# A change to a kernel

A Trainium2 kernel in raw Bass. Each change is traced through the code before it is run; then its result is given, and at the end why.

## The kernel

This version passes the check below. Parts that the changes do not touch are left out, as marked.

~~~python
import numpy as np
import concourse.bass as bass
from concourse import mybir
from concourse.alu_op_type import AluOpType as ALU
from contextlib import ExitStack
# ... lines 6 to 11 stand in the diff
AX = mybir.AxisListType
P = 128
E_DIM = 512
TILES = 4
SEQ = TILES * P
HEADS = 8
DH = E_DIM // HEADS
PAIRS = HEADS // 2
CH = E_DIM // P
VW = DH + 1
NEXP = 8
FDIM = int(E_DIM * 4 * (2.0 / 3.0))
FCH = -(-FDIM // P)
FLAST = FDIM - (FCH - 1) * P
# ... lines 26 to 28 left out
QD = 32
# ... lines 30 to 32 left out
XBUF = 5
VBUF = 2
CRING = 3
class Line:
    def __init__(self, sem):
        self.sem, self.n = sem, 0
    def inc(self, instruction, by=1):
        instruction.then_inc(self.sem, by)
        self.n += by
        return self.n
class Chain:
    def __init__(self, eng, sem):
        self.eng, self.line = eng, Line(sem)
    def __call__(self, instruction):
        self.eng.wait_ge(self.line.sem, self.line.inc(instruction))
def spread(ap, axis, n):
    ap = ap.unsqueeze(axis)
    return ap.to_broadcast([n if i == axis else s for i, s in enumerate(ap.shape)])
def newton_rsqrt(step, eng, y, v, t):
    step(eng.scalar_tensor_tensor(out=t, in0=v, scalar=-0.5, in1=y, op0=ALU.mult, op1=ALU.mult))
    step(eng.tensor_tensor(t, t, y, ALU.mult))
    step(eng.scalar_tensor_tensor(out=y, in0=t, scalar=1.5, in1=y, op0=ALU.add, op1=ALU.mult))
def attention(nc, io, NB, dram, sm_all, tg, consts):
# ... lines 56 to 59 left out
    ident, identb, ones = consts["ident"], consts["identb"], consts["ones"]
    with ExitStack() as ctx:
        def sb(name, shape, dt=FP32):
            return ctx.enter_context(nc.sbuf_tensor(name, shape, dt))
        def pb(name, shape, dt=FP32):
            return ctx.enter_context(nc.psum_tensor(name, shape, dt))
        def sem(name):
            return ctx.enter_context(nc.semaphore(name))
# ... lines 68 to 75 left out
        C = sb("C", [P, CRING * 2, SEQ])
        qw = sb("qw", [P, 2, SEQ - P])
        uv = sb("uv", [P, TILES - 1, HEADS, VW])
        S = sb("S", [P, TILES - 1, PAIRS, VW])
# ... lines 80 to 83 left out
        low = sb("low", [P, P]); cs = sb("cs", [P, P]); rise = sb("rise", [P, P]); fall = sb("fall", [P, P])
        wt = sb("wt", [P, P]); nr = sb("nr", [P, P])
        ends = sb("ends", [P, 2, TILES]); prior = sb("prior", [P, 2, TILES]); steps = sb("steps", [P, 2, HEADS])
# ... lines 87 to 101 left out
        EX = pb("EX", [P, 2, SEQ])
        QK = pb("QK", [P, 2, SEQ])
        A = pb("A", [P, 2, TILES, P])
# ... lines 105 to 107 left out
        s = {n: sem("a_" + n) for n in names}
        s_xl = [sem(f"a_xl{i}") for i in range(XBUF)]
        s_xst = [sem(f"a_xst{i}") for i in range(XBUF)]
        s_cd = [sem(f"a_cd{i}") for i in range(VBUF)]
        s_rows, s_probs = sem("a_rows"), sem("a_probs")
# ... lines 113 to 124 left out
        number, bank, freed, ahead, counts, latest = {}, {}, {}, {}, {"act": 0, "dve": 0}, {}
# ... lines 126 to 163 left out
        with nc.Block() as block:
# ... lines 165 to 253 left out
                    pool.wait_ge(tg["sem"], tg["ready"])
# ... lines 255 to 449 left out
                pe.wait_ge(consts["sem"], consts["ready"])
# ... lines 451 to 542 left out
                def product(b, p):
                    g = PAIRS * b + p
                    pe.wait_ge(s["cc"], 2 * g + 2)
                    if p == 0:
                        wait_taken(pe, "st", b, TILES - 2)
                    wait_taken(pe, "qw", b, p)
                    if g:
                        pe.wait_ge(s["an"], g)
                    for j in range(TILES):
                        for par in range(2):
                            for a in range(2):
                                r = slice(DH * a, DH * a + DH)
                                mm = pe.matmul(A[r, par, j, 0:VW], C[:, 2 * (g % CRING) + par, j * P + DH * a:j * P + DH * a + DH],
                                               vc[:, b % 2, j, 2 * p + par, :], start=(j == 0), stop=(j == 0), skip_group_check=True)
                    for j in range(1, TILES):
                        for par in range(2):
                            r = slice(DH * par, DH * par + DH)
                            mm = pe.matmul(A[:, par, j, 0:VW], qw[r, g % 2, (j - 1) * P:j * P], S[r, j - 1, p, :],
                                           start=False, stop=True, skip_group_check=True)
                    mm.then_inc(s["af"], 1)
# ... lines 563 to 633 left out
            def _(dve):
# ... lines 635 to 751 left out
                def gate_peaks(b):
# ... lines 753 to 762 left out
                    for j in range(TILES):
                        rows = slice(QD * j, QD * j + QD)
                        ins = dve.scalar_tensor_tensor(out=peaks[rows, b % 2, j * P:(j + 1) * P], in0=run[rows, :], scalar=incoming[rows, :],
                                                       in1=held[rows, 0, :].bitcast(FP32), op0=ALU.max, op1=ALU.subtract)
                    ins.then_inc(s["xm"], 1)
                def inner_factors(b):
# ... lines 769 to 771 left out
                    for j in range(1, TILES):
                        rows = slice(QD * j, QD * j + QD)
                        dve.tensor_tensor(inner[rows, b % 2, (j - 1) * P:j * P], t[rows, 0:P], held[rows, 1, :].bitcast(FP32), ALU.subtract)
                    dve.tensor_tensor(steps[:, :, :].rearrange("p j h -> p (j h)"), spot[:, :, :].rearrange("p j h -> p (j h)"),
                                      t[:, P - 1:P].to_broadcast([P, 2 * HEADS]), ALU.mult).then_inc(s["td"], 1)
                for i in range(NB + 5):
                    b1, b2, b3, b4, b5 = i - 1, i - 2, i - 3, i - 4, i - 5
# ... lines 779 to 834 left out
class Weights:
    def __init__(self, nc, io, ctx):
        def sb(name, shape, dt):
            return ctx.enter_context(nc.sbuf_tensor(name, shape, dt))
        self.io = io
        self.up = [sb("up_hi", [P, CH, FDIM], FP32R), sb("up_lo", [P, CH, FDIM], FP32R)]
        self.down = [sb("down_hi", [P, FCH, E_DIM], FP32R), sb("down_lo", [P, FCH, E_DIM], FP32R)]
        self.second = sb("down_2nd", [P, E_DIM], FP32R)
        self.raw = sb("w_raw", [P, 2, FDIM + 1], FP32)
        self.loaded = [ctx.enter_context(nc.semaphore(f"w_loaded{n}")) for n in range(2)]
        self.hi_done = ctx.enter_context(nc.semaphore("w_hi_done"))
        self.lo_done = ctx.enter_context(nc.semaphore("w_lo_done"))
        self.laid = ctx.enter_context(nc.semaphore("w_laid"))
        self.pieces = weight_pieces()
    def parts(self, m):
        kind, e, a, b = self.pieces[m]
# ... lines 851 to 859 left out
        for c in range(a, b):
            rows = P if c < FCH - 1 else FLAST
# ... lines 862 to 866 left out
    def load(self, eng, m):
        if m >= 2:
            eng.wait_ge(self.lo_done, m - 1)
        for src, raw, _, _ in self.parts(m):
            eng.dma_start(raw, src).then_inc(self.loaded[m % 2], 16)
    def hi(self, act, m):
        act.wait_ge(*self.due(m))
        for _, raw, hi, _ in self.parts(m):
            ins = act.activation(hi, raw, ACT.Copy)
        ins.then_inc(self.hi_done, 1)
    def lo(self, eng, m):
        eng.wait_ge(self.hi_done, m + 1)
        for _, raw, hi, lo in self.parts(m):
            ins = eng.tensor_tensor(lo, raw, hi.bitcast(FP32), ALU.subtract)
        ins.then_inc(self.lo_done, 1)
    def lay(self, eng, e):
        eng.wait_ge(self.lo_done, self.upto("down", e))
        hi, lo, second = (w.bitcast(FP32) for w in (self.down[0][:, FCH - 1, :], self.down[1][:, FCH - 1, :], self.second[:, :]))
        eng.dma_start(hi[FLAST:P, :], lo[0:SPARE, :]).then_inc(self.laid, 16)
        eng.dma_start(second[0:FLAST, :], hi[0:FLAST, :]).then_inc(self.laid, 16)
# ... lines 887 to 1070 stand in the diff
            return ctx.enter_context(nc.sbuf_tensor(name, shape, dt))
        def sem(name):
            return ctx.enter_context(nc.semaphore("e_" + name))
        xg = sb("xg", [P, 4, XW])
        xT = [sb("xT_hi", [P, CH, BLK], FP32R), sb("xT_lo", [P, CH, BLK], FP32R)]
        mid = [sb("mid_hi", [P, FCH, BLK], FP32R), sb("mid_lo", [P, FCH, BLK], FP32R)]
        z = sb("z", [P, 2, BLK])
        y = sb("y", [P, 4, E_DIM])
# ... lines 1079 to 1092 stand in the diff
            return P if f < FCH - 1 else FLAST
        first_down = weights.upto("down", 0)
        def down_pieces(n):
            e = n // BPE
            return [] if n % BPE or e == 0 else list(range(weights.upto("down", e) - (FCH + 1) // 2, weights.upto("down", e)))
# ... lines 1098 to 1111 stand in the diff
                        sp.wait_ge(s["y"], 4 * BPE * (e - 1))
                    sp.dma_start(bdn[:, e % 2, :], io["bdown"][e].partition_broadcast(P)).then_inc(s_bd[e % 2], 16)
                    while e + 1 < NEXP and m < weights.upto("down", e + 1):
                        weights.load(sp, m)
# ... lines 1116 to 1140 stand in the diff
                    for t in range(4):
                        m = 4 * n + t
                        pool.wait_ge(s["y"], m + 1)
# ... lines 1144 to 1153 stand in the diff
            def _(act):
# ... lines 1155 to 1163 stand in the diff
                    for at, f in enumerate(order):
                        k, r = FCH * n + at, rows_of(f)
                        act.wait_ge(s["up"], k + 1)
                        if k >= 2:
                            act.wait_ge(s["mid"], k - 1)
                        act.activation(z[0:r, k % 2, :], UP[k % 3][0:r, :], ACT.Silu, bias=bup[0:r, e // 2, f:f + 1]).then_inc(s["z"], 1)
                        if more:
                            weights.hi(act, more.pop(0))
                        if at == 1:
                            act.wait_ge(s["hi"], FCH * n + 1)
                            last = [m_[:, FCH - 1, :].bitcast(FP32) for m_ in mid]
                            act.dma_start(last[0][FLAST:P, :], last[0][0:SPARE, :]).then_inc(s["laid"], 16)
                            act.dma_start(last[1][FLAST:LAID, :], last[0][SPARE:FLAST, :]).then_inc(s["laid"], 16)
                        if at == FCH - 3 and n and n % BPE == 0:
                            weights.lay(act, e)
                    more = up_pieces(n)
                    for t in range(4):
                        if n + 1 < NBLK:
                            turn_hi(n + 1, t)
                        if more:
                            weights.hi(act, more.pop(0))
            @block.tensor
            def _(pe):
                def turn(n, c):
                    k = CH * n + c
                    if c == 0:
                        pe.wait_ge(s["rows"], 64 * (n + 1))
                    if k >= 2:
                        pe.wait_ge(s["tlo"], k - 1)
# ... lines 1193 to 1198 stand in the diff
                    e = n // BPE
                    if n % BPE == 0:
                        pe.wait_ge(weights.lo_done, weights.upto("up", e))
                    pe.wait_ge(s["tlo"], CH * (n + 1))
                    for at, f in enumerate(order):
                        k, r = FCH * n + at, rows_of(f)
                        if k >= 3:
                            pe.wait_ge(s["z"], k - 2)
                        first = True
                        for c in range(CH):
                            for wa, xa in ((0, 0), (0, 1), (1, 0)):
                                mm = pe.matmul(UP[k % 3][0:r, :], weights.up[wa][:, c, f * P:f * P + r], xT[xa][:, c, :],
                                               start=first, stop=(c == CH - 1 and wa == 1))
                                first = False
                        mm.then_inc(s["up"], 1)
                    if n % BPE == 0:
                        pe.wait_ge(weights.lo_done, weights.upto("down", e))
                    for t in range(4):
# ... lines 1217 to 1221 left out
                        first = True
                        for f in range(FCH):
# ... lines 1224 to 1226 left out
                            if f < FCH - 1:
                                parts = [(mid[ma][:, f, tt], weights.down[wa][:, f, :]) for ma, wa in ((0, 0), (0, 1), (1, 0))]
                            else:
                                parts = [(mid[0][:, f, tt], weights.down[0][:, f, :]),
                                         (mid[1][0:LAID, f, tt], weights.second[0:LAID, :])]
                                if t == 0:
                                    pe.wait_ge(s["laid"], 32 * (n + 1))
                                    pe.wait_ge(weights.laid, 48 * (e + 1))
# ... lines 1235 to 1240 stand in the diff
                def turn_lo(n, c):
                    k = CH * n + c
                    dve.wait_ge(s["thi"], k + 1)
                    dve.tensor_tensor(xT[1][:, c, :], T[c % 2][:, :], xT[0][:, c, :].bitcast(FP32), ALU.subtract).then_inc(s["tlo"], 1)
                def gate(n):
# ... lines 1246 to 1251 stand in the diff
                for n in range(NBLK):
                    e = n // BPE
                    more = down_pieces(n)
                    for at, f in enumerate(order):
                        k, r = FCH * n + at, rows_of(f)
                        dve.wait_ge(s["z"], k + 1)
                        dve.tensor_copy(mid[0][0:r, f, :], z[0:r, k % 2, :]).then_inc(s["hi"], 1)
                        dve.wait_ge(s["hi"], k + 1)
                        dve.tensor_tensor(mid[1][0:r, f, :], z[0:r, k % 2, :], mid[0][0:r, f, :].bitcast(FP32), ALU.subtract)\
                            .then_inc(s["mid"], 1)
                        if more:
                            weights.lo(dve, more.pop(0))
                    more = up_pieces(n)
                    if n % BPE == 0:
                        dve.wait_ge(s_bd[e % 2], 16 * (e // 2 + 1))
                    for t in range(4):
                        if n + 1 < NBLK:
                            if t == 0:
                                gate(n + 1)
# ... lines 1271 to 1276 stand in the diff
                            dve.wait_ge(s_sc[t], 16 * n)
                        dve.tensor_tensor(y[:, t, :], DN[m % 2][:, :], bdn[:, e % 2, :], ALU.add).then_inc(s["yp"], 1)
                        dve.wait_ge(s["yp"], m + 1)
                        dve.tensor_scalar(y[:, t, :], y[:, t, :], gs[:, n % 2, t:t + 1], None, ALU.mult).then_inc(s["y"], 1)
def program(nc, x, ctx_, g_x, g_f, igw, igb, fgw, fgb, outw, Wr, br, Wup, bup, Wdown, bdown, out):
    NB = x.shape[0]
    NTOK = NB * SEQ
    K = NTOK // NEXP
    io = dict(x=x, ctx=ctx_, igw=igw, igb=igb, fgw=fgw, fgb=fgb, outw=outw, Wr=Wr, br=br,
# ... lines 1286 to 1304 stand in the diff
                step = Chain(pool, s_con)
                step(pool.memset(ident[:, :], 0.0))
                step(pool.memset(ones[:, :], 1.0))
# ... lines 1308 to 1333 stand in the diff
    import concourse.bacc as bacc
    from concourse.bass_utils import run_bass_kernel_spmd
    nc = bacc.Bacc("TRN2", target_bir_lowering=False, num_devices=1)
    arrays, args = {}, []
    for name in _INS:
        a = np.ascontiguousarray(inputs[name])
        arrays[f"in_{name}"] = a
        args.append(nc.dram_tensor(f"in_{name}", a.shape, mybir.dt.from_np(a.dtype), kind="ExternalInput").ap())
    shape = inputs["x"].shape
# ... lines 1343 to 1346 left out
~~~

## The check

Each version is built for the chip and then run in the instruction-level simulator with its race detector on. The run must end, and the outputs must be finite and agree with the reference within bounds. A version can fail by a data race, a semaphore race, a deadlock, NaN or inf, wrong values, a read of memory that it has not written, or a refusal by the build. The simulator fills memory that was never written with NaN and refuses most reads of bytes that still belong to an earlier tile.

## Change 1, to the kernel above

~~~diff
--- before.py
+++ after.py
@@ -6,6 +6,8 @@
 FP32 = mybir.dt.float32
 FP32R = mybir.dt.float32r
 BF16 = mybir.dt.bfloat16
+FP16 = mybir.dt.float16
+U16 = mybir.dt.uint16
 I32 = mybir.dt.int32
 U32 = mybir.dt.uint32
 ACT = mybir.ActivationFunctionType
@@ -887,184 +889,160 @@
         eng.dma_start(second[FLAST:LAID, :], lo[SPARE:FLAST, :]).then_inc(self.laid, 16)
     def upto(self, kind, e):
         return max(m for m, p in enumerate(self.pieces) if p[0] == kind and p[1] <= e) + 1
-def choose(nc, dram, sm_all, slots, weights, consts, NTOK, K):
-    GROUP = P // NEXP
-    SPAN = NTOK // GROUP
-    NT = NTOK // P
-    STEPS = (SPAN - 1).bit_length()
-    VALID = 1 << STEPS
+class Select:
     TOP_BIT = 29
     LOWER = 16
-    U16 = mybir.dt.uint16
-    I16, FP16 = mybir.dt.int16, mybir.dt.float16
-    KC = K // P
-    ident = consts["ident"]
-    with ExitStack() as ctx:
+    HUGE = float(1 << 40)
+    def __init__(self, nc, ctx, sm_all, slots, ident, K):
         def sb(name, shape, dt=FP32):
-            return ctx.enter_context(nc.sbuf_tensor(name, shape, dt))
-        def sem(name):
-            return ctx.enter_context(nc.semaphore("c_" + name))
-        turned = sb("turned", [NT, NEXP, P])
-        V = sb("V", [P, SPAN])
-        hit = sb("hit", [P, SPAN], FP16)
-        over = sb("over", [P, SPAN]); same = sb("same", [P, SPAN]); rank = sb("rank", [P, SPAN])
-        place = sb("place", [P, SPAN])
-        ent = [sb("ent0", [P, SPAN], I16), sb("ent1", [P, SPAN], I16)]
-        moving = sb("moving", [P, SPAN], I16); moved = sb("moved", [P, SPAN], I16)
-        ids = sb("ids", [P, SPAN], I32)
-        count = sb("count", [P, 1], FP16); low = [sb("low0", [P, 1]), sb("low1", [P, 1])]
-        cand = sb("cand", [P, 1]); bit = sb("bit", [P, 1]); low32 = sb("low32", [P, 2], I32)
-        upper = sb("upper", [P, SPAN], I16)
-        lower = sb("lower", [P, SPAN], U16); beyond = sb("beyond", [P, SPAN], U16); key = sb("key", [P, SPAN], U16)
-        same_groups = sb("same_groups", [P, P], FP16)
-        groups32 = sb("groups32", [P, P]); before = sb("before", [P, P])
-        tot = sb("tot", [P, 1]); need = sb("need", [P, 1]); offs = sb("offs", [P, 1]); nq = sb("nq", [P, 1]); wide = sb("wide", [P, P])
-        base = sb("base", [P, P]); jump = sb("jump", [P, P])
-        slot = sb("slot", [P, KC]); home = sb("home", [P, NEXP, KC])
-        begun = sb("begun", [P, NEXP, KC, GROUP]); skip = sb("skip", [P, NEXP, KC, GROUP])
-        pst = ctx.enter_context(nc.psum_tensor("c_pst", [NT, NEXP, P], FP32))
-        pc = ctx.enter_context(nc.psum_tensor("c_pc", [P, 512], FP32))
-        s = {n: sem(n) for n in "turn out saved V pool cnt sum dve tie mm wide bases jump lower list done".split()}
-        halves = V[:, :].bitcast(U16)
-        with nc.Block() as block:
-            @block.sync
-            def _(sp):
-                for m in range(2):
-                    weights.load(sp, m)
-                sp.wait_ge(s["out"], 1)
-                sp.dma_start(dram["gates"].rearrange("e (t p) -> t e p", p=P), turned[:, :, :]).then_inc(s["saved"], 16)
-                sp.wait_ge(s["saved"], 16)
-                sp.dma_start(V[:, :], dram["gates"].rearrange("e (q n) -> (e q) n", q=GROUP)).then_inc(s["V"], 16)
-                for m in range(2, weights.upto("down", 0)):
-                    weights.load(sp, m)
-                sp.wait_ge(s["done"], 1)
-                sp.dma_start(dram["list"].rearrange("(g n) o -> g (n o)", g=P), ids[:, :]).then_inc(s["list"], 16)
-                sp.wait_ge(s["list"], 16)
-            @block.scalar
-            def _(act):
-                first = weights.upto("down", 0)
-                weights.hi(act, 0)
-                weights.hi(act, 1)
-                act.wait_ge(s["V"], 16)
-                act.activation(lower[:, :], halves[:, 0:2 * SPAN:2], ACT.Copy).then_inc(s["lower"], 1)
-                for m in range(2, first):
-                    weights.hi(act, m)
-                weights.lay(act, 0)
-                act.preload_act_table_set("silu_and_others")
-            @block.gpsimd
-            def _(pool):
-                step = Chain(pool, s["pool"])
-                g3 = groups32[:, :].rearrange("k (a b) -> k a b", b=GROUP)
-                step(pool.memset(groups32[:, :], 1.0))
-                step(pool.affine_select(out=g3, in_=g3, compare_op=ALU.is_ge, fill=0.0, base=0,
-                                        pattern=[[-GROUP, NEXP], [0, GROUP]], channel_multiplier=1))
-                step(pool.affine_select(out=g3, in_=g3, compare_op=ALU.is_ge, fill=0.0, base=GROUP - 1,
-                                        pattern=[[GROUP, NEXP], [0, GROUP]], channel_multiplier=-1))
-                step(pool.affine_select(out=before[:, :], in_=groups32[:, :], compare_op=ALU.is_gt, fill=0.0, base=0,
-                                        pattern=[[1, P]], channel_multiplier=-1))
-                step(pool.tensor_copy(same_groups[:, :], groups32[:, :]))
-                step(pool.iota(place[:, :], pattern=[[1, SPAN]], base=0, channel_multiplier=0, allow_small_or_imprecise_dtypes=True))
-                step(pool.iota(slot[:, :], pattern=[[P, KC]], base=0, channel_multiplier=1, allow_small_or_imprecise_dtypes=True))
-                step(pool.iota(home[:, :, :], pattern=[[NTOK, NEXP], [P, KC]], base=0, channel_multiplier=1, allow_small_or_imprecise_dtypes=True))
-                for m in range(weights.upto("down", 0)):
-                    weights.lo(pool, m)
-                pool.wait_ge(s["jump"], 1)
-                b3 = base[:, :].rearrange("p (e q) -> p e q", e=NEXP)
-                j3 = jump[:, :].rearrange("p (e q) -> p e q", e=NEXP)
-                for e in range(NEXP):
-                    ins = pool.tensor_tensor(begun[:, e, :, :], spread(b3[:, e, :], 1, KC), spread(slot[:, :], 2, GROUP), ALU.subtract)
-                step(ins)
-                step(pool.tensor_scalar(begun[:, :, :, :], begun[:, :, :, :], 0.0, None, ALU.is_le))
-                for e in range(NEXP):
-                    ins = pool.tensor_tensor(skip[:, e, :, 0:GROUP - 1], begun[:, e, :, 1:GROUP], spread(j3[:, e, 0:GROUP - 1], 1, KC), ALU.mult)
-                step(ins)
-                step(pool.memset(skip[:, :, :, GROUP - 1:GROUP], 0.0))
-                w = GROUP
-                while w > 1:
-                    w //= 2
-                    step(pool.tensor_tensor(skip[:, :, :, 0:w], skip[:, :, :, 0:w], skip[:, :, :, w:2 * w], ALU.add))
-                step(pool.tensor_tensor(home[:, :, :], skip[:, :, :, 0], home[:, :, :], ALU.add))
-                step(pool.tensor_copy(slots[:, :].rearrange("p (e t) -> p e t", e=NEXP), home[:, :, :]))
-            @block.tensor
-            def _(pe):
-                for e in range(NEXP):
-                    mm = pe.transpose(pst[:, e, :], sm_all[:, :, e], ident[:, :])
-                mm.then_inc(s["turn"], 1)
-                pe.wait_ge(s["pool"], 5)
-                for n in range(TOP_BIT + 1):
-                    pe.wait_ge(s["cnt"], n + 1)
-                    pe.matmul(pc[:, 0:1], same_groups[:, :], count[:, :], start=True, stop=True).then_inc(s["sum"], 1)
-                pe.wait_ge(s["tie"], 1)
-                pe.matmul(pc[:, 0:1], groups32[:, :], tot[:, :], start=True, stop=True).then_inc(s["mm"], 1)
-                pe.wait_ge(s["tie"], 2)
-                pe.matmul(pc[:, 0:1], before[:, :], offs[:, :], start=True, stop=True).then_inc(s["mm"], 1)
-                pe.wait_ge(s["wide"], 1)
-                pe.matmul(pc[:, 0:P], wide[:, :], before[:, :], start=True, stop=True)
-                pe.matmul(pc[:, P:2 * P], wide[:, :], ident[:, :], start=True, stop=True).then_inc(s["bases"], 1)
-            @block.vector
-            def _(dve):
-                step = Chain(dve, s["dve"])
-                dve.wait_ge(s["turn"], 1)
-                dve.tensor_copy(turned[:, :, :], pst[:, :, :]).then_inc(s["out"], 1)
-                dve.wait_ge(s["V"], 16)
-                step(dve.tensor_copy(upper[:, :], halves[:, 1:2 * SPAN:2].bitcast(I16)))
-                rounds = 0
-                for part, bits in enumerate((TOP_BIT - LOWER + 1, LOWER)):
-                    if part:
-                        dve.wait_ge(s["lower"], 1)
-                        step(dve.scalar_tensor_tensor(out=key[:, :], in0=upper[:, :], scalar=low[0][:, :], in1=lower[:, :], op0=ALU.is_equal, op1=ALU.mult))
-                        step(dve.tensor_scalar(beyond[:, :], upper[:, :], low[0][:, :], float((1 << LOWER) - 1), ALU.is_gt, ALU.mult))
-                        step(dve.tensor_tensor(key[:, :], key[:, :], beyond[:, :], ALU.add))
-                    value = low[part]
-                    step(dve.memset(value[:, :], 0.0))
-                    step(dve.memset(cand[:, :], float(1 << (bits - 1))))
-                    for k in range(bits - 1, -1, -1):
-                        dve.tensor_scalar(hit[:, :], (key if part else upper)[:, :], cand[:, :], 0.0, ALU.is_ge, ALU.add, accum_out=count[:, :])\
-                            .then_inc(s["cnt"], 1)
-                        rounds += 1
-                        dve.wait_ge(s["sum"], rounds)
-                        step(dve.tensor_scalar(bit[:, :], pc[:, 0:1], float(K), float(1 << k), ALU.is_ge, ALU.mult))
-                        if k:
-                            step(dve.scalar_tensor_tensor(out=cand[:, :], in0=bit[:, :], scalar=float(1 << (k - 1)), in1=value[:, :], op0=ALU.add, op1=ALU.add))
-                        step(dve.tensor_tensor(value[:, :], value[:, :], bit[:, :], ALU.add))
-                step(dve.tensor_scalar(low32[:, 0:1], low[0][:, :], float(1 << LOWER), None, ALU.mult))
-                step(dve.tensor_copy(low32[:, 1:2], low[1][:, :]))
-                step(dve.tensor_tensor(low32[:, 0:1], low32[:, 0:1], low32[:, 1:2], ALU.bitwise_or))
-                least = low32[:, 0:1].bitcast(FP32)
-                dve.wait_ge(s["pool"], 8)
-                dve.tensor_scalar(over[:, :], V[:, :], least, 0.0, ALU.is_gt, ALU.add, accum_out=tot[:, :]).then_inc(s["tie"], 1)
-                dve.tensor_scalar(same[:, :], V[:, :], least, 0.0, ALU.is_equal, ALU.add, accum_out=offs[:, :])
-                dve.wait_ge(s["mm"], 1)
-                step(dve.tensor_scalar(need[:, :], pc[:, 0:1], -1.0, float(K), ALU.mult, ALU.add))
-                dve.tensor_tensor_scan(rank[:, :], same[:, :], same[:, :], 0.0, ALU.add, ALU.bypass).then_inc(s["tie"], 1)
-                dve.wait_ge(s["mm"], 2)
-                step(dve.tensor_tensor(need[:, :], need[:, :], pc[:, 0:1], ALU.subtract))
-                step(dve.scalar_tensor_tensor(out=same[:, :], in0=rank[:, :], scalar=need[:, :], in1=same[:, :], op0=ALU.is_le, op1=ALU.mult))
-                step(dve.tensor_tensor(over[:, :], over[:, :], same[:, :], ALU.add))
-                step(dve.tensor_tensor_scan(rank[:, :], over[:, :], over[:, :], 0.0, ALU.add, ALU.bypass))
-                step(dve.tensor_copy(nq[:, :], rank[:, SPAN - 1:SPAN]))
-                dve.tensor_scalar(wide[:, :], groups32[:, :], 0.0, nq[:, :], ALU.mult, ALU.add).then_inc(s["wide"], 1)
-                step(dve.tensor_tensor(rank[:, :], place[:, :], rank[:, :], ALU.subtract))
-                step(dve.scalar_tensor_tensor(out=ent[0][:, :], in0=rank[:, :], scalar=float(VALID + 1), in1=over[:, :], op0=ALU.add, op1=ALU.mult))
-                dve.wait_ge(s["bases"], 1)
-                dve.tensor_copy(base[:, :], pc[:, 0:P])
-                dve.tensor_scalar(jump[:, :], pc[:, P:2 * P], -1.0, float(SPAN), ALU.mult, ALU.add).then_inc(s["jump"], 1)
-                for k in range(STEPS):
-                    old, new = ent[k % 2], ent[1 - k % 2]
-                    d = 1 << k
-                    step(dve.tensor_scalar(moving[:, :], old[:, :], d, None, ALU.bitwise_and))
-                    step(dve.scalar_tensor_tensor(out=new[:, :], in0=moving[:, :], scalar=0.0, in1=old[:, :], op0=ALU.is_equal, op1=ALU.mult))
-                    step(dve.tensor_tensor(moved[:, :], old[:, :], new[:, :], ALU.subtract))
-                    step(dve.tensor_tensor(new[:, 0:SPAN - d], new[:, 0:SPAN - d], moved[:, d:SPAN], ALU.add))
-                step(dve.tensor_scalar(moving[:, :], ent[STEPS % 2][:, :], VALID - 1, None, ALU.bitwise_and))
-                step(dve.tensor_tensor(rank[:, :], place[:, :], moving[:, :], ALU.add))
-                dve.tensor_scalar(ids[:, :], rank[:, :], consts["span0"][:, 0:1], None, ALU.add).then_inc(s["done"], 1)
-def experts(nc, io, dram, slots, weights, tg, consts, NTOK, K):
+            return ctx.enter_context(nc.sbuf_tensor("c_" + name, shape, dt))
+        self.sm_all, self.slots, self.ident, self.K = sm_all, slots, ident, K
+        self.KC = K // P
+        self.groups = [list(range(a, min(a + 3, self.KC))) for a in range(0, self.KC, 3)]
+        self.steps = [("turn", 0)] + [("upper", k) for k in range(self.TOP_BIT - self.LOWER, -1, -1)] \
+            + [("lower", k) for k in range(self.LOWER - 1, -1, -1)] + [("ties", 0), ("base", 0)] \
+            + [("rows", g) for g in range(len(self.groups))]
+        self.V = sb("V", [P, P]); self.key = sb("key", [P, P]); self.beyond = sb("beyond", [P, P])
+        self.hit = sb("hit", [P, P], FP16); self.early = sb("early", [P, 3, P], FP16)
+        self.over = sb("over", [P, P]); self.same = sb("same", [P, P]); self.rank = sb("rank", [P, P])
+        self.cand = [sb("cand0", [P, 1]), sb("cand1", [P, 1])]
+        self.ends = sb("ends", [P, 2])
+        self.low = sb("low", [P, 1]); self.low32 = sb("low32", [P, 2], I32)
+        self.count = sb("count", [P, 1], BF16); self.tot = sb("tot", [P, 1], BF16); self.ties = sb("ties", [P, 1], BF16)
+        self.taken = sb("taken", [P, 1], BF16)
+        self.need = sb("need", [P, 1]); self.base = sb("base", [P, 1]); self.past = sb("past", [P, 1])
+        self.begun = sb("begun", [P, 3 * P], FP16)
+        self.within = [sb("within0", [P, 3 * P], FP16), sb("within1", [P, 3 * P], FP16)]
+        self.places = sb("places", [P, P + 1], FP16)
+        self.token = sb("token", [P, self.KC])
+        self.huge = sb("huge", [P, P], BF16); self.onesb = sb("onesb", [P, P], BF16)
+        self.ahead32 = sb("ahead32", [P, P]); self.ahead = sb("ahead", [P, P], BF16)
+        self.less = sb("less", [P, 1])
+        self.slot_row = sb("slot_row", [P, K], FP16)
+        self.slot_end = sb("slot_end", [P, self.KC])
+        self.bank = ctx.enter_context(nc.psum_tensor("c_bank", [P, 512], FP32))
+        self.made, self.asked, self.answered, self.own, self.ids = (ctx.enter_context(nc.semaphore("c_" + n)) for n in
+                                                                    ("made", "asked", "answered", "own", "ids"))
+        self.MADE = 9
+        self.step = None
+    def constants(self, pool):
+        step = Chain(pool, self.made)
+        step(pool.memset(self.huge[:, :], self.HUGE))
+        step(pool.memset(self.less[:, :], -float(self.K) / P))
+        step(pool.memset(self.less[0:1, :], 0.5 - float(self.K) / P))
+        step(pool.memset(self.ahead32[:, :], 1.0))
+        step(pool.tensor_copy(self.onesb[:, :], self.ahead32[:, :]))
+        step(pool.affine_select(out=self.ahead32[:, :], in_=self.ahead32[:, :], compare_op=ALU.is_gt, fill=0.0, base=0,
+                                pattern=[[1, P]], channel_multiplier=-1))
+        pool.tensor_copy(self.ahead[:, :], self.ahead32[:, :]).then_inc(self.made, 1)
+        pool.iota(self.places[:, P:P + 1], pattern=[[0, 1]], base=0, channel_multiplier=P, allow_small_or_imprecise_dtypes=True)
+        pool.iota(self.slot_end[:, :], pattern=[[P, self.KC]], base=1, channel_multiplier=1, allow_small_or_imprecise_dtypes=True)\
+            .then_inc(self.made, 1)
+        pool.iota(self.slot_row[:, :], pattern=[[1, self.K]], base=0, channel_multiplier=0, allow_small_or_imprecise_dtypes=True)\
+            .then_inc(self.made, 1)
+    def product(self, pe, e, i):
+        kind, g = self.steps[i]
+        bank, pc = self.bank, self.bank[:, 511:512]
+        if e or i:
+            pe.wait_ge(self.asked, len(self.steps) * e + i)
+        if kind == "turn":
+            mm = pe.transpose(bank[:, 0:P], self.sm_all[:, :, e], self.ident[:, :])
+        elif kind in ("upper", "lower"):
+            mm = pe.matmul(pc, self.huge[:, :], self.count[:, :], start=True, stop=True)
+        elif kind == "ties":
+            pe.matmul(pc, self.onesb[:, :], self.tot[:, :], start=True, stop=False)
+            mm = pe.matmul(pc, self.ahead[:, :], self.ties[:, :], start=False, stop=True)
+        elif kind == "base":
+            mm = pe.matmul(pc, self.ahead[:, :], self.taken[:, :], start=True, stop=True)
+        else:
+            for j in range(len(self.groups[g])):
+                mm = pe.matmul(bank[:, j * (P + 1):(j + 1) * (P + 1)], self.within[g % 2][:, j * P:(j + 1) * P], self.places[:, :],
+                               start=True, stop=True)
+        mm.then_inc(self.answered, 1)
+    def reach(self, dve, values, cand, bit):
+        dve.tensor_scalar(self.hit[:, :], values, cand[:, :], self.less[:, :], ALU.is_ge, ALU.add, accum_out=self.count[:, :])\
+            .then_inc(self.asked, 1)
+        half = float(1 << (bit - 1)) if bit else 0.0
+        dve.tensor_scalar(self.ends[:, 0:1], cand[:, :], -half if bit else -1.0, None, ALU.add)
+        self.step(dve.tensor_scalar(self.ends[:, 1:2], cand[:, :], half, None, ALU.add))
+    def lie_within(self, dve, g):
+        first, n = self.groups[g][0] * P, len(self.groups[g]) * P
+        row = self.slot_row[:, first:first + n]
+        self.step(dve.tensor_scalar(self.begun[:, 0:n], row, self.base[:, :], None, ALU.is_ge))
+        return dve.scalar_tensor_tensor(out=self.within[g % 2][:, 0:n], in0=row, scalar=self.past[:, :], in1=self.begun[:, 0:n],
+                                        op0=ALU.is_lt, op1=ALU.mult)
+    def decide(self, dve, e, i):
+        kind, g = self.steps[i]
+        bank, pc = self.bank, self.bank[:, 511:512]
+        if self.step is None:
+            self.step = Chain(dve, self.own)
+        step = self.step
+        halves = self.V[:, :].bitcast(U16)
+        upper, lower = halves[:, 1:2 * P:2], halves[:, 0:2 * P:2]
+        dve.wait_ge(self.answered, len(self.steps) * e + i + 1)
+        if kind == "turn":
+            step(dve.memset(self.cand[0][:, :], float(1 << (self.TOP_BIT - self.LOWER))))
+            step(dve.tensor_copy(self.V[:, :], bank[:, 0:P]))
+            if e == 0:
+                dve.wait_ge(self.made, 3)
+            self.reach(dve, upper, self.cand[0], self.TOP_BIT - self.LOWER)
+        elif kind in ("upper", "lower"):
+            old, new = self.cand[(i - 1) % 2], self.cand[i % 2]
+            step(dve.tensor_scalar(new[:, :], pc, self.ends[:, 0:1], self.ends[:, 1:2], ALU.max, ALU.min))
+            if g:
+                self.reach(dve, upper if kind == "upper" else self.key[:, :], new, g - 1)
+            elif kind == "upper":
+                dve.tensor_copy(self.low[:, :], new[:, :])
+                step(dve.scalar_tensor_tensor(out=self.key[:, :], in0=upper, scalar=new[:, :], in1=lower, op0=ALU.is_equal, op1=ALU.mult))
+                step(dve.tensor_scalar(self.beyond[:, :], upper, new[:, :], float((1 << self.LOWER) - 1), ALU.is_gt, ALU.mult))
+                step(dve.memset(new[:, :], float(1 << (self.LOWER - 1))))
+                step(dve.tensor_tensor(self.key[:, :], self.key[:, :], self.beyond[:, :], ALU.add))
+                self.reach(dve, self.key[:, :], new, self.LOWER - 1)
+            else:
+                step(dve.tensor_scalar(self.low32[:, 0:1], self.low[:, :], float(1 << self.LOWER), None, ALU.mult))
+                step(dve.tensor_copy(self.low32[:, 1:2], new[:, :]))
+                step(dve.tensor_tensor(self.low32[:, 0:1], self.low32[:, 0:1], self.low32[:, 1:2], ALU.bitwise_or))
+                least = self.low32[:, 0:1].bitcast(FP32)
+                step(dve.tensor_scalar(self.over[:, :], self.V[:, :], least, 0.0, ALU.is_gt, ALU.add, accum_out=self.tot[:, :]))
+                dve.tensor_scalar(self.same[:, :], self.V[:, :], least, 0.0, ALU.is_equal, ALU.add, accum_out=self.ties[:, :])\
+                    .then_inc(self.asked, 1)
+                dve.wait_ge(self.asked, len(self.steps) * e + i + 1)
+                step(dve.tensor_tensor_scan(self.rank[:, :], self.same[:, :], self.same[:, :], 0.0, ALU.add, ALU.bypass))
+        elif kind == "ties":
+            step(dve.tensor_scalar(self.need[:, :], pc, -1.0, float(self.K), ALU.mult, ALU.add))
+            step(dve.scalar_tensor_tensor(out=self.same[:, :], in0=self.rank[:, :], scalar=self.need[:, :], in1=self.same[:, :], op0=ALU.is_le, op1=ALU.mult))
+            step(dve.tensor_tensor(self.over[:, :], self.over[:, :], self.same[:, :], ALU.add))
+            step(dve.tensor_tensor_scan(self.rank[:, :], self.over[:, :], self.over[:, :], 0.0, ALU.add, ALU.bypass))
+            dve.tensor_copy(self.taken[:, :], self.rank[:, P - 1:P]).then_inc(self.asked, 1)
+        elif kind == "base":
+            step(dve.tensor_copy(self.base[:, :], pc))
+            if e == 0:
+                dve.wait_ge(self.made, self.MADE)
+            step(dve.tensor_tensor(self.past[:, :], self.base[:, :], self.rank[:, P - 1:P], ALU.add))
+            step(dve.tensor_scalar(self.places[:, 0:P], self.rank[:, :], self.base[:, :], None, ALU.add))
+            self.lie_within(dve, 0).then_inc(self.asked, 1)
+            dve.wait_ge(self.asked, len(self.steps) * e + i + 1)
+            step(self.lie_within(dve, 1))
+        else:
+            for j, b in enumerate(self.groups[g]):
+                at = j * (P + 1)
+                ins = dve.tensor_scalar(self.early[:, j, :], bank[:, at:at + P], self.slot_end[:, b:b + 1], bank[:, at + P:at + P + 1],
+                                        ALU.is_lt, ALU.add, accum_out=self.token[:, b:b + 1])
+            ins.then_inc(self.asked, 1)
+            dve.wait_ge(self.asked, len(self.steps) * e + i + 1)
+            a, b = self.groups[g][0], self.groups[g][-1] + 1
+            dve.tensor_copy(self.slots[:, e * self.KC + a:e * self.KC + b], self.token[:, a:b]).then_inc(self.ids, 1)
+            if g + 2 < len(self.groups):
+                step(self.lie_within(dve, g + 2))
+    def listed(self, n):
+        e, last = n * TILES // self.KC, (n * TILES + TILES - 1) % self.KC
+        return len(self.groups) * e + last // 3 + 1
+def experts(nc, io, dram, sm_all, slots, weights, tg, consts, NTOK, K):
     BLK = 4 * P
     BPE = K // BLK
     NBLK = NEXP * BPE
     ident = consts["ident"]
-    rows_v, list_v = dram["xf"], dram["list"]
+    rows_v = dram["xf"]
     out_rows = io["out"].rearrange("b s e -> (b s) e")
     with ExitStack() as ctx:
         def sb(name, shape, dt=FP32):
@@ -1079,14 +1057,13 @@
         gs = sb("gs", [P, 2, 4])
         bup = sb("bup", [P, NEXP // 2, FCH])
         bdn = sb("bdn", [P, 2, E_DIM])
-        idx = sb("idx", [P, 2, 4], I32)
         UP = [ctx.enter_context(nc.psum_tensor(f"UP{n}", [P, BLK], FP32)) for n in range(3)]
         DN = [ctx.enter_context(nc.psum_tensor(f"DN{n}", [P, E_DIM], FP32)) for n in range(2)]
         T = [ctx.enter_context(nc.psum_tensor(f"TT{n}", [P, BLK], FP32)) for n in range(2)]
         s = {n: sem(n) for n in "bup rows up z hi mid dn yp y tfull thi tlo gs dve laid".split()}
-        s_ix = [sem(f"ix{n}") for n in range(2)]
         s_sc = [sem(f"sc{n}") for n in range(4)]
         s_bd = [sem(f"bd{n}") for n in range(2)]
+        select = Select(nc, ctx, sm_all, slots, ident, K)
         order = [FCH - 1] + list(range(FCH - 1))
         turn_of = {f: at for at, f in enumerate(order)}
         def rows_of(f):
@@ -1098,14 +1075,22 @@
         def up_pieces(n):
             e = (n + 1) // BPE
             return list(range(weights.upto("up", e) - CH, weights.upto("up", e))) if (n + 1) % BPE == 0 and e % 2 == 0 and e < NEXP else []
+        SELECT_AT = (2, 4, 6, 8)
+        def next_steps(n, t):
+            e, first = n // BPE + 1, ((n % BPE) * 4 + t) * len(SELECT_AT)
+            return {f: first + j for j, f in enumerate(SELECT_AT) if e < NEXP and first + j < len(select.steps)}
         with nc.Block() as block:
             @block.sync
             def _(sp):
                 full = (FCH - 1) * P
+                for m in range(2):
+                    weights.load(sp, m)
                 with nc.allow_non_contiguous_dma(reason="biases by partition, once"):
                     for g in range(NEXP // 2):
                         sp.dma_start(bup[:, g, 0:FCH - 1], io["bup"][g, 0:full].rearrange("(c p) -> p c", p=P)).then_inc(s["bup"], 16)
                         sp.dma_start(bup[0:FLAST, g, FCH - 1:FCH], io["bup"][g, full:FDIM].unsqueeze(1)).then_inc(s["bup"], 16)
+                for m in range(2, first_down):
+                    weights.load(sp, m)
                 m = first_down
                 for e in range(NEXP):
                     if e >= 2:
@@ -1116,25 +1101,18 @@
                         m += 1
             @block.gpsimd
             def _(pool):
-                def list_rows(n):
-                    if n >= 2:
-                        for t in range(4):
-                            pool.wait_ge(s_sc[t], 16 * (n - 1))
-                    for t in range(4):
-                        pool.indirect_dma_start(idx[:, n % 2, t:t + 1], None, list_v, bass.IndirectOffsetOnAxis(
-                            ap=slots[:, 4 * n + t:4 * n + t + 1], axis=0)).then_inc(s_ix[n % 2], 16)
                 def gather(n):
-                    pool.wait_ge(s_ix[n % 2], 64 * (n // 2 + 1))
+                    pool.wait_ge(select.ids, select.listed(n))
                     if n >= 1:
                         pool.wait_ge(s["tfull"], CH * n)
                         pool.wait_ge(s["gs"], n)
                     for t in range(4):
                         pool.indirect_dma_start(xg[:, t, :], None, rows_v, bass.IndirectOffsetOnAxis(
-                            ap=idx[:, n % 2, t:t + 1].bitcast(U32), axis=0)).then_inc(s["rows"], 16)
-                list_rows(0)
+                            ap=slots[:, 4 * n + t:4 * n + t + 1], axis=0)).then_inc(s["rows"], 16)
+                select.constants(pool)
+                for m in range(first_down):
+                    weights.lo(pool, m)
                 gather(0)
-                if NBLK > 1:
-                    list_rows(1)
                 for n in range(NBLK):
                     if n + 1 < NBLK:
                         gather(n + 1)
@@ -1144,10 +1122,8 @@
                         if n % BPE == 0 and n and t == 0:
                             for u in range(4):
                                 pool.wait_ge(s_sc[u], 16 * n)
-                        pool.indirect_dma_start(out_rows, bass.IndirectOffsetOnAxis(ap=idx[:, n % 2, t:t + 1].bitcast(U32), axis=0),
+                        pool.indirect_dma_start(out_rows, bass.IndirectOffsetOnAxis(ap=slots[:, m:m + 1], axis=0),
                                                 y[:, t, :], None, compute_op=ALU.add).then_inc(s_sc[t], 16)
-                    if n + 2 < NBLK:
-                        list_rows(n + 2)
                 for t in range(4):
                     pool.wait_ge(s_sc[t], 16 * NBLK)
             @block.scalar
@@ -1155,9 +1131,13 @@
                 def turn_hi(n, c):
                     act.wait_ge(s["tfull"], CH * n + c + 1)
                     act.activation(xT[0][:, c, :], T[c % 2][:, :], ACT.Copy).then_inc(s["thi"], 1)
+                for m in range(first_down):
+                    weights.hi(act, m)
+                act.preload_act_table_set("silu_and_others")
                 act.wait_ge(s["bup"], 16 * NEXP)
                 for c in range(CH):
                     turn_hi(0, c)
+                weights.lay(act, 0)
                 for n in range(NBLK):
                     e = n // BPE
                     more = down_pieces(n)
@@ -1193,6 +1173,10 @@
                     for t in range(4):
                         mm = pe.transpose(T[c % 2][:, t * P:(t + 1) * P], xg[:, t, c * P:(c + 1) * P], ident[:, :])
                     mm.then_inc(s["tfull"], 1)
+                for i in range(len(select.steps)):
+                    if i == 1:
+                        pe.wait_ge(select.made, 7)
+                    select.product(pe, 0, i)
                 for c in range(CH):
                     turn(0, c)
                 for n in range(NBLK):
@@ -1235,6 +1219,8 @@
                             for lhs, rhs in parts:
                                 mm = pe.matmul(DN[m % 2][:, :], lhs, rhs, start=first, stop=(f == FCH - 1 and lhs is parts[-1][0]))
                                 first = False
+                            if f in next_steps(n, t):
+                                select.product(pe, e + 1, next_steps(n, t)[f])
                         mm.then_inc(s["dn"], 1)
             @block.vector
             def _(dve):
@@ -1246,6 +1232,8 @@
                     e = n // BPE
                     dve.wait_ge(s["rows"], 64 * (n + 1))
                     dve.tensor_scalar(gs[:, n % 2, :], xg[:, :, E_DIM + e], tg["ap"][:, 1:2], None, ALU.mult).then_inc(s["gs"], 1)
+                for i in range(len(select.steps)):
+                    select.decide(dve, 0, i)
                 gate(0)
                 for c in range(CH):
                     turn_lo(0, c)
@@ -1271,6 +1259,8 @@
                             turn_lo(n + 1, t)
                         if more:
                             weights.lo(dve, more.pop(0))
+                        for i in next_steps(n, t).values():
+                            select.decide(dve, e + 1, i)
                         m = 4 * n + t
                         dve.wait_ge(s["dn"], m + 1)
                         if n:
@@ -1286,19 +1276,15 @@
               Wup=Wup, bup=bup, Wdown=Wdown, bdown=bdown, out=out)
     dram = {
         "xf": nc.dram_tensor("rows_scratch", (NTOK, XW), FP32).ap(),
-        "gates": nc.dram_tensor("gates_scratch", (NEXP, NTOK), FP32).ap(),
-        "list": nc.dram_tensor("list_scratch", (NEXP * NTOK, 1), I32).ap(),
     }
     with ExitStack() as c:
         def sb(name, shape, dt=FP32):
             return c.enter_context(nc.sbuf_tensor(name, shape, dt))
         ident = sb("ident", [P, P]); ones = sb("ones", [P, P]); identb = sb("identb", [P, P], BF16)
         tgt = sb("tanh_g", [P, 2])
-        span0 = sb("span0", [P, 1]); part = sb("part", [P, 1], I32)
         sm_all = sb("sm_all", [P, NB * TILES, NEXP])
         slots = sb("slots", [P, NEXP * K // P], U32)
-        s_con, s_g, s_tg, s_sp = (c.enter_context(nc.semaphore(n)) for n in ("s_con", "s_g", "s_tg", "s_sp"))
-        SPAN = NTOK // (P // NEXP)
+        s_con, s_g, s_tg = (c.enter_context(nc.semaphore(n)) for n in ("s_con", "s_g", "s_tg"))
         with nc.Block() as block:
             @block.gpsimd
             def _(pool):
@@ -1308,26 +1294,18 @@
                 step(pool.affine_select(out=ident[:, :], in_=ident[:, :], compare_op=ALU.not_equal, fill=1.0,
                                         base=0, pattern=[[-1, P]], channel_multiplier=1))
                 step(pool.tensor_copy(identb[:, :], ident[:, :]))
-                step(pool.iota(part[:, :], pattern=[[0, 1]], base=0, channel_multiplier=SPAN))
             @block.scalar
             def _(act):
                 act.dma_start(tgt[:, 0:1], g_x.partition_broadcast(P)).then_inc(s_g, 16)
                 act.dma_start(tgt[:, 1:2], g_f.partition_broadcast(P)).then_inc(s_g, 16)
                 act.wait_ge(s_g, 32)
                 act.activation(tgt[:, :], tgt[:, :], ACT.Tanh).then_inc(s_tg, 1)
-            @block.vector
-            def _(dve):
-                dve.wait_ge(s_con, 5)
-                dve.tensor_scalar(part[:, :], part[:, :], NTOK - 1, None, ALU.bitwise_and).then_inc(s_sp, 1)
-                dve.wait_ge(s_sp, 1)
-                dve.tensor_copy(span0[:, :], part[:, :]).then_inc(s_sp, 1)
-        consts = dict(ident=ident, identb=identb, ones=ones, span0=span0, sem=s_con, ready=5)
+        consts = dict(ident=ident, identb=identb, ones=ones, sem=s_con, ready=4)
         tg = dict(sem=s_tg, ready=1, ap=tgt)
         attention(nc, io, NB, dram, sm_all, tg, consts)
         with ExitStack() as wctx:
             weights = Weights(nc, io, wctx)
-            choose(nc, dram, sm_all, slots, weights, consts, NTOK, K)
-            experts(nc, io, dram, slots, weights, tg, consts, NTOK, K)
+            experts(nc, io, dram, sm_all, slots, weights, tg, consts, NTOK, K)
 _INS = ["x", "ctx_1024", "g_xattn", "g_ffn", "L0_xattn_igate_w", "L0_xattn_igate_b", "L0_xattn_fgate_w", "L0_xattn_fgate_b",
         "L0_xattn_out_w", "L0_ffn_Wr", "L0_ffn_br", "L0_ffn_W_up", "L0_ffn_b_up", "L0_ffn_W_down", "L0_ffn_b_down"]
 def kernel(**inputs):
~~~

### Trace

1. Diff by hunk.
   - Dtypes: `FP16` and `U16` become global.
   - `choose` and its block go. `Select` comes: one PSUM bank `c_bank`, semaphores made, asked, answered, own and ids, and about thirty SBUF tensors.
   - `experts`: `idx`, `s_ix` and `list_rows` go, and `slots` holds token ids.
   - sync takes the first weight loads, gpsimd the constants and first `lo` pieces, and scalar the first `hi` pieces and `lay(act, 0)`.
   - tensor and vector get all steps for expert 0 up front, then steps for e+1 inside the down loop.
   - `program`: the gates and list DRAM scratch, `span0` and `part` go; `ready` becomes 4.

2. Shapes. `pe.transpose(bank[:, 0:P], self.sm_all[:, :, e], ...)` needs NB*TILES = 128, so NTOK = 16384, K = 2048, KC = 16, BPE = 4 and NBLK = 32. The input shapes are not printed. With them, `groups` has 6 entries (3,3,3,3,3,1) and `steps` has 1+14+16+2+6 = 39. Slots per expert are 4*4*4 = 64, so all 39 fit. The last falls at index 9: block 2 of the expert, t = 1.

3. Space. PSUM: UP 3, DN 2, T 2, bank 1 = 8 banks, exactly full. SBUF bytes per partition:
   - weights: 43680 + 45056 + 2048 + 10928 = 101712;
   - experts with XW at 520 (its definition is left out): 8320 + 16384 + 45056 + 4096 + 8192 + 32 + 176 + 4096 = 86352;
   - outer: 512 + 512 + 256 + 8 + 4096 + 512 = 5896;
   - Select: about 12214.

   The total is near 206200. The Trainium skill gives about 208 KiB usable, 212992. About 6.8 KB remain, which small padding does not consume.

4. `made`. Chain steps are huge 1, less 2, less row 0 3, ahead32 4, onesb 5, affine 6; then ahead 7, slot_end 8, slot_row 9. `MADE = 9` agrees. PE waits for 7 before i = 1, covering huge, onesb and ahead. Vector waits 3 before `less`, and 9 before `places` and `slot_row`. The iota into `places[:, P:P+1]` has no increment; it sits in front of the slot_end iota, whose increment comes later in the same per-core FIFO. `ready=4`: ident memset, ones memset, affine_select and identb copy make 4.

5. Handshake. Product (e,i) waits asked >= 39e+i; decide (e,i) waits answered >= 39e+i+1. Does each decide raise asked once? turn: `reach`. upper and lower with g: `reach`. upper g=0: `reach` on the key. lower g=0: the ties instruction. ties: taken. base: `lie_within(0)`. rows: the last `early`. One each, 39 in all. So (1,0) waits 39, after the last bank read of expert 0.

6. Bank conflicts. Every vector read of `pc` or `bank` precedes that step's asked increment, directly or through `step`. The next PE write waits for that increment, so no overlap exists in `c_bank`.

7. Search. Turn sets cand = 8192 and reach bit 13 gives ends 4096 and 12288. The product is 2^40*(count - 2048 + 0.5), whose magnitude is at least 2^39, so max/min picks one end. Bit 1 moves by 1. Bit 0 gives cand or cand-1. This is right for 14 bits and, on `key`, 16 bits. Values above the upper half become 65535, which passes every candidate. `less` is -16, or -15.5 on row 0. This requires scalar2 to seed the accumulator once rather than be added to each element. The former calls used 0.0 and do not decide it; the Trainium skill does not say. The constant -K/P, and `bank[:, at+P]` as a token base, both follow the seed reading. bf16 holds 112.5 exactly (8 significant bits).

8. Cand parity. i=0 writes cand[0], i=1 writes cand[1], and i=14 writes cand[0]. There, `low` copies `new`, two stepped instructions follow, and only then is `new` memset. The unstepped `low` copy is covered by those later increments on the in-order engine. `ends[:, 0:1]` likewise precedes the stepped `ends[:, 1:2]`.

9. Ties and places. PE forms the total above plus ties in earlier partitions; need = K minus that. `rank <= need` selects exactly K in all. `places` is at most 2048, exact in fp16; column P is at most 16256 = 127*128, exact too. The rows matmul picks the one chunk holding slot s. Counting `places < s+1` plus 128q gives the token id. `slot_end` starts at 1, which agrees. N = 387 columns fit one bank; each group is start and stop, so cleared bits harm nothing.

10. `within` parity. Product rows g=1 waits for decide rows 0, issued after `step(self.lie_within(dve, 1))`. Group 2 overwrites within[0] only after rows 0 is answered, and the next product waits for a later increment. `begun` is reused only after a wait on its reader.

11. Operand rules. `early` takes one PSUM tensor and a PSUM pointer scalar; pointer scalars do not count towards the one-PSUM-input limit. Both pointer scalars are fp32. Matmul pairs are bf16/bf16 and fp16/fp16. The accumulator is bf16 where `count` was fp16 before; a builder check that separates these is not shown.

12. Deadlock in the down loop? Vector at (n,t) does `turn_lo(n+1, t)`, decides, then waits dn. PE's product at f=4 needs the decide of the product at f=2, so PE must have issued turn(n+1,t) by then. That call lies in lines left out (1217 to 1221, or 1224 to 1226). Placement ahead of the f loop closes it; the printed lines show nothing contrary. `mm` for dn stays f=10.

13. Gather. `listed` for n=0..3 is 2, 3, 4, 6; n=4 gives 8. Gather(4) is issued in pool iteration 3; vector finishes expert 1 in block 2, so no cycle arises. The `list_rows` waits protected only `idx`. `slots` columns are written once each, so nothing is left unguarded. The scatter waits on `s_sc` at expert changes remain.

14. `lo_done` now rises from pool, then vector, in one block. Could they mix? Scalar's first later `hi` follows `weights.lay(act, 0)`, which waits lo_done >= first_down; vector's `lo` waits that `hi`. All pool increments therefore come first. Startup: sync loads, scalar hi, pool lo, then gather(0), turn, turn_hi, lay. Scalar's `bup` wait is 128 from eight DMAs, issued before sync's waiting loads. No cycle.

15. Weighing. No certain fault was found. The riskiest new access is PE's reading of `count`, `within` and the bank reuse, closed by `pe.wait_ge(self.asked, len(self.steps) * e + i)`. Remaining doubts are the seed meaning, the unseen place of `turn`, and bf16 accumulation in the build. The forecast is a pass.

Verdict before the run: it passes the check (chance of passing: 77 in 100).

### Result

The version passed the check. It also gave the right result on a Trainium2 chip.

## Why change 1 passed

A near version failed with a data race:

~~~text
RaceCondition: Single-core race (core 0)
WRITE(c_hit) without proper synchronization with prior op WRITE(c_hit) which is DVE instruction #2717, but this WRITE is only synchronized with DVE instructions through #2716.
[cut]
~~~

From that version to this one:

~~~diff
--- before.py
+++ after.py
@@ -904,5 +904,5 @@
             + [("rows", g) for g in range(len(self.groups))]
         self.V = sb("V", [P, P]); self.key = sb("key", [P, P]); self.beyond = sb("beyond", [P, P])
-        self.hit = sb("hit", [P, P], FP16)
+        self.hit = sb("hit", [P, P], FP16); self.early = sb("early", [P, 3, P], FP16)
         self.over = sb("over", [P, P]); self.same = sb("same", [P, P]); self.rank = sb("rank", [P, P])
         self.cand = [sb("cand0", [P, 1]), sb("cand1", [P, 1])]
@@ -1027,5 +1027,5 @@
             for j, b in enumerate(self.groups[g]):
                 at = j * (P + 1)
-                ins = dve.tensor_scalar(self.hit[:, :], bank[:, at:at + P], self.slot_end[:, b:b + 1], bank[:, at + P:at + P + 1],
+                ins = dve.tensor_scalar(self.early[:, j, :], bank[:, at:at + P], self.slot_end[:, b:b + 1], bank[:, at + P:at + P + 1],
                                         ALU.is_lt, ALU.add, accum_out=self.token[:, b:b + 1])
             ins.then_inc(self.asked, 1)
~~~

The easiest place to break was the `rows` branch. Its loop issues up to three `dve.tensor_scalar` instructions back to back, and only the last is counted, by `ins.then_inc(self.asked, 1)`. Nothing waits between them, so each needs its own output bytes. `self.early[:, j, :]` gives them, and `self.token[:, b:b + 1]` does the same for the accumulator output.

The near version wrote `self.hit[:, :]` for every `j`. Its message names `WRITE(c_hit)` against `WRITE(c_hit)`, DVE #2717, with synchronization only through #2716. The pair is two neighbouring trips of this loop: `early` is the only difference, and a wait stands between every other two writes of `hit`.

The rule comes from the message: two Vector writes of the same bytes need a wait between them, although one queue issues them. The Trainium skill's VectorE page reports stale same-engine reads after writes on trn2, and does not measure this write pair.

Between groups, `dve.wait_ge(self.asked, ...)` orders reuse of `early`. In `reach`, `hit` is reused safely because the stepped write of `self.ends[:, 1:2]` is waited on first. In the old `choose`, a stepped `bit` instruction stood between two writes of `hit`.

The trace in hindsight. The forecast was right. The byte sum recounts to 206174 of about 208 KiB. The trace has a gap, though: steps 6 and 10 cover bank reads, `within` and `begun`, but no step asks whether the uncounted `rows` instructions share an output. Step 11 looks at `early` only for operand legality, so the risk behind the near version stayed unexamined.

Step 7 guessed that the second scalar seeds the accumulator once; the right values support that. Step 11's doubt about bf16 accumulation is settled by the build. Step 12 rested on the left-out place of `turn`; the finished run shows no deadlock there. Step 2 inferred the token count from the transpose and step 3 assumed `XW`, neither of which is printed; the build accepted the space.

To carry over. When a Vector loop issues several instructions and counts only the last, check that each trip's main output, even a discarded one beside `accum_out`, has its own bytes or a wait before reuse.
